# A change to a kernel

A Trainium2 kernel in raw Bass. Each change is traced through the code before it is run; then its result is given, and at the end why.

## The inputs

From the reference program:

~~~python
kernel_name = 'mk_macaron_d1_jaxref_r4_9a4957'
~~~

The reference program's inputs, by name, type and shape:

~~~text
L0_attn_x: float32 [4, 1024, 256]
L0_attn_ln_w: float32 [256]
L0_attn_ln_b: float32 [256]
L0_attn_W_in: float32 [256, 1120]
L0_attn_conv_w: float32 [4, 1, 544]
L0_attn_conv_b: float32 [544]
L0_attn_A_log: float32 [64]
L0_attn_Dp: float32 [64]
L0_attn_dt_bias: float32 [64]
L0_attn_rms_w: float32 [512]
L0_attn_W_out: float32 [512, 256]
L0_ffn_router_w: float32 [8, 256]
L0_ffn_w1: float32 [8, 256, 512]
L0_ffn_w2: float32 [8, 512, 256]
~~~

## The kernel

This version passes the check below. Parts that the changes do not touch are left out, as marked.

~~~python
import math
from contextlib import ExitStack
import concourse.bass as bass
from concourse import mybir
F32, F16 = mybir.dt.float32, mybir.dt.float16
U32, I32 = mybir.dt.uint32, mybir.dt.int32
ALU = mybir.AluOpType
ACT = mybir.ActivationFunctionType
AX = mybir.AxisListType
ds = bass.ds
P = 128
B, T, D = 4, 1024, 256
E, HID = 8, 512
QT = P // B
NT = B * T // P
KD, KH = D // P, HID // P
CAP = B * T + P
NS = 2 * NT + E
WSCALE = 64.0
EPS = 1e-5
# ... lines 21 to 45 stand in the diff
    def at(self, tile):
        self.base, self.n = tile * self.per + self.before * self.per, 0
    def link(self, ins):
        self.n += 1
        ins.then_inc(self.sem, 1)
        self.eng.wait_ge(self.sem, self.base + self.n)
    def done(self):
        assert self.n == self.per, (self.n, self.per)
def build(nc, a, out):
    with ExitStack() as ctx:
        def sb(name, shape, dt=F32):
            return ctx.enter_context(nc.sbuf_tensor(name, shape, dt))
# ... lines 58 to 60 left out
        X = sb("X", [P, NT * D])
        w1 = {h: sb(f"w1{h}", [P, E * KD * HID], F16) for h in "hl"}
        w2 = {h: sb(f"w2{h}", [P, E * KH * D], F16) for h in "hl"}
        rw = sb("rw", [P, KD * E])
        cst = sb("cst", [P, C_OFF[-1]])
        cst16 = sb("cst16", [P, 3 * P], F16)
        def const(i, n=None):
            return cst[:, C_OFF[i]:C_OFF[i] + (n or C_W[i])]
        ident = const(C_ID)
        ident16, before16, ones16 = (cst16[:, i * P:(i + 1) * P] for i in range(3))
        mv = sb("mv", [P, 2 * NT])
# ... lines 72 to 79 stand in the diff
            n = cols * (1 if dt != F16 else 0) or cols // 2
            at, used[0] = used[0], used[0] + n
            assert used[0] <= ARENA, used[0]
# ... lines 83 to 89 stand in the diff
        ix = [sb(f"ix{p}", [P, E], U32) for p in range(2)]
        ixf = [sb(f"ixf{p}", [P, 2]) for p in range(2)]
        oh = [sb(f"oh{p}", [P, 2 * E]) for p in range(2)]
        ohb = [sb(f"ohb{p}", [P, E], F16) for p in range(2)]
        ohacc = [sb(f"ohacc{p}", [P, E], F16) for p in range(2)]
        dm = [sb(f"dm{p}", [P, 1]) for p in range(2)]
        ed = [sb(f"ed{p}", [P, 1]) for p in range(2)]
        den = [sb(f"den{p}", [P, 2]) for p in range(2)]
        rk = [sb(f"rk{p}", [P, E]) for p in range(2)]
# ... lines 99 to 111 stand in the diff
        nti = sb("nti", [P, E], I32)
# ... lines 113 to 126 stand in the diff
        hh = [carve(HID, F16) for p in range(HB)]
        hl = [carve(HID, F16) for p in range(HB)]
# ... lines 129 to 136 stand in the diff
        R = [carve(NH * QT) for p in range(2)]
        bd = carve(NH * B * HP)
        wz = sb("wz", [P, KD * DI])
# ... lines 140 to 142 left out
        wo = sb("wo", [P, NB * D])
        vec = sb("vec", [P, V_OFF[-1]])
        negA = sb("negA", [P, NH])
        xm = sb("xm", [P, D])
        xn = sb("xn", [P, D])
        xnT = [sb(f"xnT{p}", [P, D]) for p in range(2)]
        U = [sb(f"U{p}", [P, (NB + 1) * B * (QT + DC - 1)]) for p in range(2)]
        cv = sb("cv", [P, (NB + 1) * P])
        th = sb("th", [P, (NB + 1) * P])
        bm = sb("bm", [B * DS_, P])
        cm = [sb(f"cm{p}", [B * DS_, P]) for p in range(2)]
        bt = [sb(f"bt{p}", [P, B * DS_]) for p in range(2)]
        cbr = sb("cbr", [P, QT])
        cb = [sb(f"cb{p}", [P, QT]) for p in range(2)]
# ... lines 157 to 162 left out
        dd = sb("dd", [B * DS_, NH])
        Hs = sb("Hs", [B * DS_, DI])
# ... lines 165 to 171 left out
        GT = carve(DI)
        xd = carve(DI)
# ... lines 174 to 177 left out
        def S(name):
            if name not in s:
                s[name] = sem(name)
            return s[name]
        def hold(eng, name):
# ... lines 183 to 188 stand in the diff
        ov = out.rearrange("b (k t) d -> k b t d", t=QT)
        NCHUNK = E * KD * HID // 2048
        def sync_load(sp):
            sp.dma_start(cst[:, :], a["consts"]).then_inc(S("const_in"), 16)
            sp.dma_start(cst16[:, :], a["consts16"]).then_inc(S("const_in"), 16)
            sp.dma_start(rw[:, :], a["router"].rearrange("(c p) e -> p c e", p=P)).then_inc(S("const_in"), 16)
            for b in range(B):
                sp.dma_start(X[b * QT:(b + 1) * QT, :].rearrange("t (k d) -> t k d", d=D),
                             a["x"][b].rearrange("(k t) d -> t k d", t=QT)).then_inc(S("x_in"), 16)
# ... lines 198 to 200 left out
            for v in views:
                for c in range(NCHUNK):
                    if n >= 2:
                        sp.wait_ge(S("stage_used"), n - 1)
                    for j in range(2):
                        sp.dma_start(stage[n % 2][:, j * 1024:(j + 1) * 1024].rearrange("p (c h) -> p c h", c=v[0].shape[1]),
                                     v[2 * c + j]).then_inc(S(f"stage_in{n % 2}"), 16)
                    n += 1
        def split_weights(dve, act):
            n = 0
            for w in (w1, w2):
                for c in range(NCHUNK):
                    hi, lo = (w[h][:, c * 2048:(c + 1) * 2048] for h in "hl")
                    if act:
                        act.wait_ge(S(f"stage_in{n % 2}"), 32 * (n // 2 + 1))
                        act.activation(hi, stage[n % 2][:, :], ACT.Copy, scale=WSCALE).then_inc(S("high_done"), 1)
                    else:
                        dve.wait_ge(S("high_done"), n + 1)
                        dve.scalar_tensor_tensor(out=lo, in0=stage[n % 2][:, :], scalar=WSCALE, in1=hi,
                                                 op0=ALU.mult, op1=ALU.subtract).then_inc(S("stage_used"), 1)
                    n += 1
        def stats(dve, r):
            ch = Chain(dve, S("stats_chain"), 3, r * NT)
            with dve.Fori(0, NT // 2) as i:
                for p in range(2):
                    k = i * 2 + p
                    ch.at(k)
                    ch.link(dve.bn_stats(st[p][:, :], Xk(k)))
                    hold(dve, "dve")
                    ch.link(dve.bn_aggr(mv1[p][:, :], st[p][:, :]))
                    ch.link(dve.tensor_copy(row(mv, k, 2), mv1[p][:, :]))
                    ch.done()
            v = mv[:, :].rearrange("p (k two) -> p k two", two=2)[:, :, 1]
            dve.tensor_scalar(var[:, :], v, EPS, None, ALU.add).then_inc(S("var"), 1)
        def pool_rstd(pool, r):
# ... lines 236 to 246 stand in the diff
            if r == 0:
                dve.sem_inc(S("xh_free"), 2)
            def norm(k, p):
                dve.wait_ge(S("xh_free"), k + 1 + r * RUN["xh_free"])
                dve.tensor_scalar(xh[p][:, :], Xk(k), row(mv, k, 2)[:, 0:1], row(rstd, k, 1),
                                  ALU.subtract, ALU.mult).then_inc(S("xh"), 1)
            def low(k, q):
                p = q % 2
                dve.wait_ge(S("hi"), k + 1 + r * RUN["hi"])
                dve.tensor_tensor(drow[q][:, D:2 * D], xh[p][:, :], drow[q][:, 0:D], ALU.subtract)\
                    .then_inc(S("lo"), 1)
            def choose(k, q, more=True):
                p = q % 2
                ch.at(k)
                dve.wait_ge(S("logit_ps"), k + 1 + r * RUN["logit_ps"])
                ch.link(dve.tensor_copy(lg[p][:, :], banks[2 + p][:, 0:E]))
                hold(dve, "dve")
                ch.link(dve.max(out=mx[p][:, :], in_=lg[p][:, :]))
                dve.tensor_tensor(dm[p][:, :], mx[p][:, 1:2], mx[p][:, 0:1], ALU.subtract).then_inc(S("dm"), 1)
                hold(dve, "dve")
                ch.link(dve.max_index(ix[p][:, :], mx[p][:, :], lg[p][:, :]))
                ch.link(dve.tensor_copy(ixf[p][:, :], ix[p][:, 0:2]))
                for j in range(2):
                    ch.link(dve.tensor_scalar(oh[p][:, j * E:(j + 1) * E], const(C_IOTA), ixf[p][:, j:j + 1], None,
                                              ALU.is_equal))
                dve.tensor_tensor(ohb[p][:, :], oh[p][:, 0:E], oh[p][:, E:2 * E], ALU.add).then_inc(S("ohb"), 1)
                if more:
                    low(k + 1, (q + 1) % NROW)
                dve.wait_ge(S("ohb"), k + 1 + r * RUN["ohb"])
                dve.wait_ge(S("ohacc"), k + 1 + r * RUN["ohacc"])
                dve.wait_ge(S("rank_ps"), k + 1 + r * RUN["rank_ps"])
                dve.tensor_tensor(ohacc[1 - p][:, :], ohacc[p][:, :], ohb[p][:, :], ALU.add)\
                    .then_inc(S("ohacc"), 1)
                ch.link(dve.tensor_tensor(rk[p][:, :], banks[4 + p][:, 0:E], const(C_ECAP), ALU.add))
                ch.link(dve.tensor_tensor_reduce(junk[:, 0:E], rk[p][:, :], oh[p][:, 0:E], 1.0, 0.0, ALU.mult,
                                                 ALU.add, slotf[p][:, 0:1]))
# ... lines 283 to 290 stand in the diff
                ch.link(dve.reciprocal(row(wts, k * 2, 1), den[p][:, 0:1]))
                ch.link(dve.tensor_tensor(wts[:, ds(k * 2 + 1, 1)], row(wts, k * 2, 1), ed[p][:, :], ALU.mult))
                ch.done()
            def step(i, q):
                norm(i * NROW + q + 1, (q + 1) % 2)
                choose(i * NROW + q, q)
            norm(0, 0)
            low(0, 0)
            with dve.Fori(0, NT // NROW - 1) as i:
                for q in range(NROW):
                    step(i, q)
            for q in range(NROW - 1):
                step(NT // NROW - 1, q)
            choose(NT - 1, NROW - 1, False)
            dve.wait_ge(S("count_ps"), 1 + r * RUN["count_ps"])
            c2 = Chain(dve, S("table_chain"), TABLE_STEPS, r)
            c2.at(0)
            c2.link(dve.tensor_copy(cnt[:, :], banks[4][:, 0:E]))
            c2.link(dve.tensor_tensor(pade[:, :], cnt[:, :], const(C_ECAP), ALU.add))
            c2.link(dve.tensor_scalar(pade[:, :], pade[:, :], const(C_TRI), None, ALU.add))
            c2.link(dve.tensor_copy(padi[:, :], pade[:, :]))
            dve.sem_inc(S("pad"), 1)
            c2.link(dve.tensor_scalar(ntf[:, 0:E], cnt[:, :], float(P - 1), None, ALU.add))
            c2.link(dve.tensor_copy(nti[:, :], ntf[:, 0:E]))
            c2.link(dve.tensor_scalar(nti[:, :], nti[:, :], int(math.log2(P)), None, ALU.arith_shift_right))
            c2.link(dve.tensor_copy(ntf[:, 0:E], nti[:, :]))
            c2.link(dve.tensor_copy(cum[:, 0:1], ntf[:, 0:1]))
# ... lines 318 to 345 stand in the diff
                act.sem_inc(S("drow_free"), NROW)
            def rows(k, q):
                p = q % 2
# ... lines 349 to 354 stand in the diff
                act.wait_ge(S("lo"), k + 1 + r * RUN["lo"])
                act.wait_ge(S("hi"), k + 1 + r * RUN["hi"])
                act.sem_inc(S("xh_free"), 1)
            def ratio(k, q):
                act.wait_ge(S("dm"), k + 1 + r * RUN["dm"])
                act.activation(ed[q % 2][:, :], dm[q % 2][:, :], ACT.Exp).then_inc(S("ed"), 1)
            def step(i, q):
                k = i * NROW + q
                rows(k + 1, (q + 1) % NROW)
                ratio(k, q)
                used(k + 1)
            rows(0, 0)
            used(0)
            with act.Fori(0, NT // NROW - 1) as i:
                for q in range(NROW):
                    step(i, q)
            for q in range(NROW - 1):
                step(NT // NROW - 1, q)
            ratio(NT - 1, NROW - 1)
        def route_pe(pe, r):
            pe.wait_ge(S("const_in"), 48)
            def logits(k, p):
                pe.wait_ge(S("xh"), k + 1 + r * RUN["xh"])
# ... lines 378 to 380 left out
                pe.wait_ge(S("xt"), k + 1 + r * RUN["xt"])
# ... lines 382 to 385 left out
            def ranks(k, p):
                pe.wait_ge(S("ohb"), k + 1 + r * RUN["ohb"])
                pe.wait_ge(S("ohacc"), k + 1 + r * RUN["ohacc"])
                pe.matmul(banks[4 + p][:, 0:E], before16, ohb[p][:, :], start=True, stop=False)
                pe.matmul(banks[4 + p][:, 0:E], ones16, ohacc[p][:, :], start=False, stop=True)\
                    .then_inc(S("rank_ps"), 1)
            logits(0, 0)
            with pe.Fori(0, NT // 2 - 1) as i:
# ... lines 394 to 399 left out
            pe.wait_ge(S("ohacc"), NT + 1 + r * RUN["ohacc"])
            pe.wait_ge(S("slot"), NT + r * RUN["slot"])
            pe.matmul(banks[4][:, 0:E], ones16, ohacc[0][:, :], start=True, stop=True).then_inc(S("count_ps"), 1)
        def route_pool(pool, r):
            if r == 0:
                pool.sem_inc(S("scat_free"), NROW)
            def sent(i, q):
                pool.wait_ge(S(f"scat_{q}"), i * 32 + 32 + r * RUN["scat"])
                pool.sem_inc(S("scat_free"), 1)
                pool.sem_inc(S("drow_free"), 1)
            def send(i, q):
# ... lines 411 to 416 stand in the diff
                                            drow[q][:, :], None).then_inc(S(f"scat_{q}"), 16)
                if q >= 2:
                    sent(i, q - 2)
                elif not isinstance(i, int):
                    sent(i - 1, q + 2)
            for q in range(NROW):
                send(0, q)
            with pool.Fori(1, NT // NROW) as i:
                for q in range(NROW):
                    send(i, q)
# ... lines 427 to 449 stand in the diff
            base = {}
            def expert(t):
                if t % PACK == 0:
                    w = t // PACK
                    words[w] = pe.value_load(octi[0:1, w:w + 1], min_val=0, max_val=E ** PACK - 1)
                e = (words[t // PACK] >> (3 * (t % PACK))) & (E - 1)
                base[t] = pe.snap(e * (KD * HID), min_val=0, max_val=(E - 1) * KD * HID)
            def turn(t):
                n = r * NS + t
                pe.wait_ge(S(f"xin_{t % XIN}"), 16 * (t // XIN + 1 + r * (NS // XIN)))
                if n >= 2:
                    pe.wait_ge(S("xth"), n - 1)
                for c in range(4):
                    m = pe.transpose(banks[t % 2].bitcast(F16)[:, c * P:(c + 1) * P], xin[t % XIN][:, c * P:(c + 1) * P],
                                     ident16)
                m.then_inc(S("turned"), 1)
            def up(t):
# ... lines 467 to 471 left out
                for m in range(KH):
                    o = banks[2 + t % 2][:, m * P:(m + 1) * P]
                    for c in range(KD):
                        hi, lo = x[:, c * P:(c + 1) * P], x[:, (KD + c) * P:(KD + c + 1) * P]
                        for n_, (w, v) in enumerate((("h", hi), ("h", lo), ("l", hi))):
                            mm = pe.matmul(o, w1[w][:, ds(base[t] + (c * HID + m * P), P)], v,
                                           start=c == 0 and n_ == 0, stop=c == KD - 1 and n_ == 2)
                mm.then_inc(S("up"), 1)
            def down(t):
                n = r * NS + t
                pe.wait_ge(S("hl"), n + 1)
                if n >= 2:
                    pe.wait_ge(S("ysb"), n - 1)
# ... lines 485 to 499 left out
        def experts_act(act, r):
# ... lines 501 to 511 left out
            def yout(t):
                n = r * NS + t
                act.wait_ge(S("down"), n + 1)
                if t >= YB or r:
                    act.wait_ge(S(f"yst_{t % YB}"), 16 * (t // YB) + r * YST)
                act.activation(ysb[t % YB][:, :], banks[4 + t % 2][:, 0:D], ACT.Copy).then_inc(S("ysb"), 1)
# ... lines 518 to 522 left out
        def experts_dve(dve, r):
            def take(t):
                n = r * NS + t
                dve.wait_ge(S("turned"), n + 1)
# ... lines 527 to 532 stand in the diff
                if n >= 2:
                    dve.wait_ge(S("hl"), n - 1)
                dve.tensor_tensor(hq[t % 2][:, :], hr[t % 2][:, :], hr[t % 2][:, :], ALU.mult).then_inc(S("hq"), 1)
# ... lines 536 to 539 left out
                dve.tensor_tensor(hl[t % HB][:, :], hq[t % 2][:, :], hh[t % HB][:, :], ALU.subtract).then_inc(S("hl"), 1)
            take(0)
            for t in range(NS):
# ... lines 543 to 574 stand in the diff
            return ap.unsqueeze(2).to_broadcast([ap.shape[0], NH, n])
        def by_head(ap):
            return ap.rearrange("p (h e) -> p h e", h=NH)
        def taps(p, lo, n):
            return U[p][:, :].rearrange("p (j b t) -> p j b t", b=B, t=QT + DC - 1)[:, :, :, lo:lo + n]
        def mamba_load(sp):
            for t, name in ((wz, "wz"), (wx, "wx"), (wbc, "wbc"), (wdt, "wdt"), (wo, "wo")):
                sp.dma_start(t[:, :].rearrange("p (c n) -> p c n", n=a[name].shape[1]),
                             a[name].rearrange("(c p) n -> p c n", p=P)).then_inc(S("m_in"), 16)
            sp.dma_start(vec[:, :], a["vectors"]).then_inc(S("m_in"), 16)
        def pipeline(eng, turn):
# ... lines 586 to 589 left out
            with eng.Fori(1, NT // 2 - 1) as n:
# ... lines 591 to 594 left out
            turn(NT, "D")
        def after(eng, name, count):
            if not isinstance(count, int) or count > 0:
                eng.wait_ge(S(name), count)
# ... lines 599 to 601 left out
        GRP = NH // 4 * QT
        def mamba_dve(dve):
# ... lines 604 to 609 left out
            ca = Chain(dve, S("m_chain_a"), 8)
            cb_ = Chain(dve, S("m_chain_b"), 15)
            ce = Chain(dve, S("m_chain_e"), 3)
            cd = Chain(dve, S("m_chain_d"), 2)
# ... lines 614 to 622 stand in the diff
                hold(dve, "dve")
                ca.link(dve.bn_aggr(ma[:, 6:8], ma[:, 0:6]))
                dve.tensor_scalar(ma[:, 8:9], ma[:, 7:8], EPS, None, ALU.add).then_inc(S("m_va"), 1)
            def norm(k, p):
                dve.wait_ge(S("m_ra"), k + 1)
                ca.link(dve.tensor_scalar(xm[:, :], Xk(k), ma[:, 6:7], ma[:, 9:10], ALU.subtract, ALU.mult))
                ca.link(dve.bn_stats(mb[:, 0:6], xm[:, :]))
                hold(dve, "dve")
                ca.link(dve.bn_aggr(mb[:, 6:8], mb[:, 0:6]))
                dve.tensor_scalar(mb[:, 8:9], mb[:, 7:8], EPS, None, ALU.add).then_inc(S("m_vb"), 1)
            def norm2(k, p):
                ca.link(dve.tensor_tensor(Xk(k), Xk(k), xm[:, :], ALU.add))
                ca.done()
                dve.wait_ge(S("m_rb"), k + 1)
                dve.tensor_scalar(xn[:, :], xm[:, :], mb[:, 6:7], mb[:, 9:10], ALU.subtract, ALU.mult)\
                    .then_inc(S("m_xn"), 1)
            def dt_in(k, p):
                dve.wait_ge(S("m_dtp"), k + 1)
                dve.tensor_tensor(v, banks[0][:, 2 * P:2 * P + NH], vc(V_DTB), ALU.add).then_inc(S("m_v"), 1)
# ... lines 642 to 644 left out
            def dt_out(k, p):
                cb_.at(k)
                dve.wait_ge(S("m_e"), k + 1)
                cb_.link(dve.tensor_scalar(den_, e_, 2.0, None, ALU.add))
# ... lines 649 to 676 left out
            def silu(k, p):
# ... lines 678 to 682 left out
                dve.tensor_tensor(bm[:, :], th[0:n, NB * P:], const(C_HALF)[0:n, :], ALU.mult).then_inc(S("m_g"), 1)
                dve.tensor_tensor(cm[p][:, :], th[n:2 * n, NB * P:], const(C_HALF)[n:2 * n, :], ALU.mult)\
                    .then_inc(S("m_g"), 1)
            def cbs(k, p):
# ... lines 687 to 689 left out
                dve.tensor_tensor(cb[p][:, :], cbr[:, :], const(C_QM), ALU.mult).then_inc(S("m_cb"), 1)
                dve.wait_ge(S("m_xs"), k + 1)
                ce.link(dve.tensor_tensor(by_head(dtx[p][:, :]), by_head(xs[p][:, :]), heads(dt_[p][:, :], HP), ALU.mult))
                dve.sem_inc(S("m_dtx"), 1)
                ce.done()
            def gate_in(k, p):
                dve.wait_ge(S("m_tz"), k + 1)
                dve.scalar_tensor_tensor(out=gz[p][:, :], in0=tz[:, :], scalar=1.0, in1=banks[3][:, :],
                                         op0=ALU.add, op1=ALU.mult).then_inc(S("m_gz"), 1)
# ... lines 699 to 705 left out
            def state(k, p):
                dve.wait_ge(S("m_sp"), k + 1)
                dve.wait_ge(S("m_Hd"), k + 1)
                dve.tensor_tensor(Hs[:, :], Hs[:, :], banks[7][0:B * DS_, :], ALU.add).then_inc(S("m_state"), 1)
# ... lines 710 to 720 left out
            def finish(k, p):
# ... lines 722 to 725 left out
                dve.sem_inc(S("m_x"), 1)
                cd.done()
            def turn(i, parts, odd=None):
# ... lines 729 to 735 left out
                if "D" in parts:
# ... lines 737 to 749 left out
                if "D" in parts:
# ... lines 751 to 756 left out
                    dt_out(i + 2, p)
                if "B" in parts:
                    cbs(i + 1, 1 - p)
# ... lines 760 to 780 stand in the diff
                pool.tensor_tensor(ap_out, ap_in, mhalf[:, 0:1], ALU.pow).then_inc(S(sem_out), 1)
            def history(k, p):
                pool.wait_ge(S("m_U"), k) if not isinstance(k, int) or k else pool.wait_ge(S("m_hist_set"), 1)
                after(pool, "m_tap", (k - 1) * NTAP)
                hold(pool, "pool")
                for j in range(NB + 1):
                    m = pool.tensor_copy(taps(p, 0, DC - 1)[:, j], taps(1 - p, QT, DC - 1)[:, j])
                m.then_inc(S("m_hist"), 1)
            def exponents(k, p):
                pool.wait_ge(S("m_a"), k + 1)
                after(pool, "m_intra", (k - 1) * 2)
                hold(pool, "pool")
                for g in range(4):
                    n = NH // 8
                    pairs = a_[p][:, (g // 2) * (NH // 2):(g // 2 + 1) * (NH // 2)].rearrange("p (x r) -> p r x", x=2)
                    pool.tensor_tensor(R[p][:, g * GRP:(g + 1) * GRP].rearrange("p (r x t) -> p r x t", x=2, t=QT),
                                       pairs[:, g % 2 * n:(g % 2 + 1) * n].unsqueeze(3).to_broadcast([P, n, 2, QT]),
                                       const(C_QM).unsqueeze(1).unsqueeze(1).to_broadcast([P, n, 2, QT]), ALU.mult)\
                        .then_inc(S("m_R"), 1)
            def state(k, p):
                pool.wait_ge(S("m_yi"), k + 1)
                hold(pool, "pool")
                pool.tensor_tensor(by_head(Hs[:, :]), by_head(Hs[:, :]), heads(dd[:, :], HP), ALU.mult)\
                    .then_inc(S("m_Hd"), 1)
            def skip_path(k, p):
                after(pool, "m_G", k)
                hold(pool, "pool")
                pool.tensor_tensor(by_head(xd[:, :]), by_head(xs[p][:, :]), heads(vc(V_DP), HP), ALU.mult)\
                    .then_inc(S("m_xd"), 1)
            def add_moved(k, p):
                pool.wait_ge(S("m_xd"), k + 1)
                pool.wait_ge(S("m_y2"), k * (16 * NMOVE) + 16 * NMOVE)
                hold(pool, "pool")
                pool.tensor_tensor(xd[:, :], xd[:, :], y2[:, :], ALU.add).then_inc(S("m_t1"), 1)
            def rms(k, p):
                pool.wait_ge(S("m_ss"), k + 1)
                hold(pool, "pool")
                pool.tensor_scalar(mss[:, 1:2], mss[:, 0:1], 1.0 / DI, 4.0 * EPS, ALU.mult, ALU.add)\
                    .then_inc(S("m_ms"), 1)
                power("m_ms", "m_rr", mss[:, 1:2], mss[:, 2:3], k)
# ... lines 821 to 827 stand in the diff
                if "C" in parts:
                    state(i, p)
                if "A" in parts:
                    power("m_va", "m_ra", ma[:, 8:9], ma[:, 9:10], i + 2)
                if "D" in parts:
# ... lines 833 to 835 left out
                if "D" in parts:
# ... lines 837 to 841 left out
        def mamba_sync(sp):
            def move(k):
                after(sp, "m_t1", k)
                for j in range(4):
                    if j % 2 == 0:
                        sp.wait_ge(S("m_y1"), k * 2 + (j // 2 + 1))
# ... lines 848 to 856 stand in the diff
            act.activation(negA[:, :], negA[:, :], ACT.Exp).then_inc(S("m_expA"), 1)
            def normed(k, p):
                act.wait_ge(S("m_xT"), k + 1)
# ... lines 860 to 863 left out
            def channels(k, p):
                act.wait_ge(S("m_up"), k + 1)
                act.activation(taps(p, DC - 1, QT)[:, 0:NB], banks[1][:, :].rearrange("p (j b t) -> p j b t", b=B, t=QT),
                               ACT.Copy).then_inc(S("m_U1"), 1)
                act.activation(taps(p, DC - 1, QT)[:, NB], banks[2][:, 0:P].rearrange("p (b t) -> p b t", t=QT),
                               ACT.Copy).then_inc(S("m_U"), 1)
            def out_of_heads(k, p, g):
                after(act, "m_y2", k * (16 * NMOVE))
                act.wait_ge(S("m_intra"), k * 2 + (g + 1))
                for n in range(2):
                    for x in range(2):
                        j = 2 * g + x
                        o = y1[j * QT:(j + 1) * QT, :].rearrange("t (b r e) -> t r b e", b=B, e=HP)
                        u = banks[6 + n][j * QT:(j + 1) * QT, :].rearrange("t (r x b e) -> t r x b e", x=2, b=B, e=HP)
                        m = act.activation(o[:, n * 8:(n + 1) * 8], u[:, :, x], ACT.Copy)
                m.then_inc(S("m_y1"), 1)
            def turn(i, parts, odd=None):
                p = parity(i, odd)
                if "C" in parts:
                    act.wait_ge(S("m_ep"), i + 1)
                    act.activation(ee[:, :], banks[0][:, 0:2 * NH], ACT.Exp)
                    act.activation(dd[:, :], banks[0][0:B * DS_, 2 * NH:3 * NH], ACT.Exp).then_inc(S("m_ee"), 1)
# ... lines 886 to 921 left out
                if "B" in parts:
                    act.wait_ge(S("m_xsp"), i + 2)
                    after(act, "m_xd", i)
                    act.activation(xs[1 - p][:, :], banks[4][:, :], ACT.Copy, scale=0.5).then_inc(S("m_xs"), 1)
            pipeline(act, turn)
        def mamba_pe(pe):
# ... lines 928 to 960 left out
            def state(k, p):
                pe.wait_ge(S("m_yi"), k + 1)
                pe.wait_ge(S("m_dtxw"), k + 1)
                pe.matmul(banks[7][0:B * DS_, :], bt[p][:, :], dtxw[:, :], start=True, stop=True).then_inc(S("m_sp"), 1)
# ... lines 965 to 1007 left out
            def turned_channels(k, p):
# ... lines 1009 to 1013 left out
                n = B * DS_
# ... lines 1015 to 1018 left out
            def turn(i, parts, odd=None):
# ... lines 1020 to 1026 left out
                if "D" in parts:
# ... lines 1028 to 1030 left out
                if "D" in parts:
# ... lines 1032 to 1036 left out
                if "A" in parts:
                    project_in(i + 2, p)
                if "C" in parts:
                    intra(i, p, 1)
# ... lines 1041 to 1055 stand in the diff
            sync_load(sp)
            mamba_load(sp)
# ... lines 1058 to 1064 stand in the diff
            route_act(act, 0)
            experts_act(act, 0)
# ... lines 1067 to 1072 stand in the diff
            route_pool(pool, 0)
            experts_store(pool, 0)
            mamba_pool(pool)
# ... lines 1076 to 1082 stand in the diff
            stats(dve, 0)
            split_weights(dve, None)
            route_dve(dve, 0)
# ... lines 1086 to 1098 left out
def constants():
    import numpy as np
    p = np.arange(P)[:, None]
    q = np.arange(P)[None, :]
    same = p // QT == q // QT
    parts = {
        C_ID: p == q,
        C_INC: same & (p <= q),
        C_GT: same & (p > q),
        C_BLK: p // QT == (np.arange(B * DS_)[None, :] // DS_),
        C_HALF: 0.5 * (p % (B * DS_) // DS_ == q // QT),
        C_QM: p % QT <= np.arange(QT)[None, :],
        C_BM: p // QT == np.arange(B)[None, :],
        C_IOTA: np.broadcast_to(np.arange(E)[None, :], (P, E)),
        C_ECAP: np.broadcast_to(CAP * np.arange(E)[None, :], (P, E)),
# ... lines 1114 to 1119 stand in the diff
    return np.ascontiguousarray(c32), c16
def kernel(**inputs):
    import numpy as np
    import concourse.bacc as bacc
    from concourse.bass_utils import run_bass_kernel_spmd
    g = {k.replace("L0_", ""): np.asarray(v) for k, v in inputs.items()}
    c32, c16 = constants()
    W = g["attn_W_in"]
    channels = np.concatenate([np.arange(DI), DI + np.arange(2 * DS_).reshape(2, 1, DS_).repeat(B, 1).ravel()])
    cw = g["attn_conv_w"][:, 0, channels].reshape(DC, NB + 1, P).transpose(2, 1, 0).reshape(P, -1)
    cbias = g["attn_conv_b"][channels].reshape(NB + 1, P).T
    rows = [np.broadcast_to(g[n], (P, NH)) for n in ("attn_dt_bias", "attn_Dp", "attn_A_log")]
    vectors = np.concatenate([g["attn_ln_w"].reshape(KD, P).T, g["attn_ln_b"].reshape(KD, P).T, cw, cbias,
                              g["attn_rms_w"].reshape(NB, P).T] + rows, axis=1)
    arrays = {
        "x": g["attn_x"], "router": g["ffn_router_w"].T, "w1": g["ffn_w1"], "w2": g["ffn_w2"],
        "wz": W[:, 0:DI], "wx": W[:, DI:2 * DI],
        "wbc": W[:, 2 * DI:][:, np.arange(2 * DS_).reshape(2, 1, DS_).repeat(B, 1).ravel()],
# ... lines 1138 to 1140 left out
    arrays = {k: np.ascontiguousarray(v) for k, v in arrays.items()}
    nc = bacc.Bacc("TRN2", target_bir_lowering=False, num_devices=1)
    a = {k: nc.dram_tensor(f"in_{k}", v.shape, mybir.dt.from_np(v.dtype), kind="ExternalInput").ap()
         for k, v in arrays.items()}
    out = nc.dram_tensor("out", (B, T, D), F32, kind="ExternalOutput").ap()
# ... lines 1146 to 1148 left out
~~~

## The check

Each version is built for the chip and then run in the instruction-level simulator with its race detector on. The run must end, and the outputs must be finite and agree with the reference within bounds. A version can fail by a data race, a semaphore race, a deadlock, NaN or inf, wrong values, a read of memory that it has not written, or a refusal by the build. The simulator fills memory that was never written with NaN and refuses most reads of bytes that still belong to an earlier tile. The race detector takes semaphore waits and drains, with what follows from them, as order. Queue order serves between TensorE's matmuls and transposes, except in the row-tile case below; on another engine it does not order a compute instruction's write after an earlier compute instruction's read, whatever the distance. It also counts as data races, when nothing orders them, two engines on one PSUM bank and 32-partition quadrant, reads included; two matmuls from different row tiles of one tiling mode into one bank and quadrant; and two Pool instructions in which different Q7 cores both read or both write the same 16 partitions, the cores being counted from each operand's start partition. A wait on an engine's compute instruction covers its earlier compute instructions. Most reads of SBUF or PSUM bytes last written under another tensor's name are refused, padding included.

## Change 1, to the kernel above

~~~diff
--- before.py
+++ after.py
@@ -21,25 +21,28 @@
 DI, DS_, DC, NH = 512, 16, 4, 64
 HP = DI // NH
 NB = DI // P
-C_ID, C_INC, C_GT, C_BLK, C_HALF, C_QM, C_BM, C_IOTA, C_ECAP, C_TRI, C_TAB, C_OCT = range(12)
+C_ID, C_INC, C_GT, C_BLK, C_HALF, C_QM, C_BM, C_IOTA, C_ECAP, C_TRI, C_TAB, C_OCT, C_TOK = range(13)
 NROW = 4
 PACK = 8
 XIN, YB, HB = 4, 3, 3
+ROW = 2 * D + 6
+SPARE = NS - 2 * NT
+NIDX, NYL = 12, 8
 ARENA = 8 * 1024
 CLAMP = -110.0
 DOWN = 2.0 ** -20
 A_LOG_MAX = 88.0
-C_W = [P, P, P, B * DS_, P, QT, B, E, E, 1, NS, NS]
+C_W = [P, P, P, B * DS_, P, QT, B, E, E, 1, NS, NS, 2 * (NT + 1)]
 C_OFF = [sum(C_W[:i]) for i in range(len(C_W) + 1)]
 V_LNW, V_LNB, V_CW, V_CB, V_RMS, V_DTB, V_DP, V_AL = range(8)
 V_W = [KD, KD, (NB + 1) * DC, NB + 1, NB, NH, NH, NH]
 V_OFF = [sum(V_W[:i]) for i in range(len(V_W) + 1)]
-RUN = dict.fromkeys(("var", "rstd", "count_ps", "pad", "table", "slots"), 1)
+RUN = dict.fromkeys(("var", "rstd", "count_ps", "pad", "table"), 1)
 RUN |= dict.fromkeys(("xh", "xh_free", "hi", "lo", "logit_ps", "dm", "ohb", "rank_ps", "scat_free", "ed", "xt_ps", "xt",
-                      "slot", "drow_free", "yg_free", "gi"), NT)
-RUN |= {"ohacc": NT + 1, "padded": 16 * E, "scat": 32 * NT // NROW, "yg": 16 * NT, "xnew": 0}
+                      "slot", "tok", "drow_free"), NT)
+RUN |= {"ohacc": NT + 1, "padded": 16 * E, "scat": 32 * NT // NROW}
 YST = 16 * (NS // YB)
-TABLE_STEPS = 46
+TABLE_STEPS = 26
 class Chain:
     def __init__(self, eng, sem, per_tile, before=0):
         self.eng, self.sem, self.per, self.before = eng, sem, per_tile, before
@@ -72,8 +75,8 @@
         var = sb("var", [P, NT])
         rstd = sb("rstd", [P, NT])
         mhalf = sb("mhalf", [P, NT])
-        disp = nc.dram_tensor("disp", (E * CAP, 2 * D), F16, kind="Internal").ap()
-        yrows = nc.dram_tensor("yrows", (NS * P, D), F32, kind="Internal").ap()
+        disp = nc.dram_tensor("disp", (E * CAP + SPARE * P, ROW), F16, kind="Internal").ap()
+        ychosen = nc.dram_tensor("ychosen", (2 * NT * P + 2 * P * NS, D), F32, kind="Internal").ap()
         arena = sb("arena", [P, ARENA])
         used = [0]
         def carve(cols, dt=F32, rows=P):
@@ -83,7 +86,7 @@
             v = arena[0:rows, at:at + n]
             return v if dt == F32 else v.bitcast(dt)
         xh = [carve(D) for p in range(2)]
-        drow = [carve(2 * D, F16) for p in range(NROW)]
+        drow = [carve(ROW, F16) for p in range(NROW)]
         xT = [carve(D) for p in range(2)]
         lg = [sb(f"lg{p}", [P, E]) for p in range(2)]
         mx = [sb(f"mx{p}", [P, E]) for p in range(2)]
@@ -99,13 +102,10 @@
         junk = sb("junk", [P, 2 * E])
         slotf = [sb(f"slotf{p}", [P, 2]) for p in range(2)]
         sloti = [sb(f"sloti{p}", [P, 2], U32) for p in range(NROW)]
-        slots = sb("slots", [P, 2 * NT], U32)
-        slotd = sb("slotd", [P, 2 * NT])
-        eidx = sb("eidx", [P, 2 * NT])
-        eadd = sb("eadd", [P, 2 * NT])
-        shift = sb("shift", [P, E])
+        didx = sb("didx", [P, NIDX], U32)
+        place = [sb(f"place{p}", [P, 1]) for p in range(2)]
         wts = sb("wts", [P, 2 * NT])
-        zrow = sb("zrow", [P, 2 * D], F16)
+        zrow = sb("zrow", [P, ROW], F16)
         cnt = sb("cnt", [P, E])
         pade = sb("pade", [P, E])
         padi = sb("padi", [P, E], U32)
@@ -113,14 +113,12 @@
         ntf = sb("ntf", [P, 2 * E])
         cum = sb("cum", [P, E])
         skip = sb("skip", [P, E])
-        tcl = sb("tcl", [1, NS])
-        past = sb("past", [1, NS * E])
-        tabf = sb("tabf", [1, 2 * NS])
+        tabf = sb("tabf", [P, 2 * NS])
         tabi = sb("tabi", [1, 2 * NS], I32)
         octf = sb("octf", [1, NS + NS // PACK])
         octi = sb("octi", [1, NS // PACK], I32)
         route_end = used[0]
-        xin = [carve(2 * D, F16) for p in range(XIN)]
+        xin = [carve(ROW, F16) for p in range(XIN)]
         xTh = [carve(4 * P, F16) for p in range(2)]
         hr = [carve(HID) for p in range(2)]
         hq = [carve(HID) for p in range(2)]
@@ -129,8 +127,10 @@
         ysb = [carve(D) for p in range(YB)]
         used[0] = route_end
         stage = [carve(2048) for p in range(2)]
-        gi = [sb(f"gi{p}", [P, 2], U32) for p in range(2)]
-        yg = [[sb(f"yg{p}{j}", [P, D]) for j in range(2)] for p in range(2)]
+        past = carve(NS * E)
+        used[0] = route_end
+        yl = [carve(2 * D) for p in range(NYL)]
+        yg = [sb(f"yg{p}", [P, 2 * D]) for p in range(2)]
         mv1 = [sb(f"mv1{p}", [P, 2]) for p in range(2)]
         st = [sb(f"st{p}", [P, 6]) for p in range(2)]
         used[0] = 0
@@ -183,6 +183,8 @@
             eng.sem_inc(S(f"held_{name}"), 1)
         def Xk(k):
             return X[:, ds(k * D, D)] if not isinstance(k, int) else X[:, k * D:(k + 1) * D]
+        def tail(t):
+            return t[:, 2 * D:ROW].bitcast(F32)
         def row(t, k, n):
             return t[:, ds(k * n, n)]
         xv = a["x"].rearrange("b (k t) d -> k b t d", t=QT)
@@ -236,11 +238,19 @@
             if r == 0:
                 pool.memset(mhalf[:, :], -0.5).then_inc(S("mhalf_set"), 1)
                 pool.memset(zrow[:, :], 0.0).then_inc(S("zrow_set"), 1)
+                pool.wait_ge(S("zrow_set"), 1)
+                pool.wait_ge(S("const_in"), 48)
+                hold(pool, "pool")
+                pool.tensor_copy(tail(zrow)[:, 0:2], const(C_TOK)[:, 2 * NT:]).then_inc(S("zrow_set"), 1)
+                pool.wait_ge(S("zrow_set"), 2)
+                hold(pool, "pool")
+                for i in range(SPARE):
+                    pool.dma_start(disp[E * CAP + i * P:E * CAP + (i + 1) * P, :], zrow[:, :]).then_inc(S("spare"), 16)
             pool.wait_ge(S("mhalf_set"), 1)
             pool.wait_ge(S("var"), 1 + r * RUN["var"])
             pool.tensor_tensor(rstd[:, :], var[:, :], mhalf[:, :], ALU.pow).then_inc(S("rstd"), 1)
         def route_dve(dve, r):
-            ch = Chain(dve, S("route_chain"), 14, r * NT)
+            ch = Chain(dve, S("route_chain"), 13, r * NT)
             dve.wait_ge(S("rstd"), 1 + r * RUN["rstd"])
             dve.memset(ohacc[0][:, :], 0.0).then_inc(S("ohacc"), 1)
             dve.wait_ge(S("const_in"), 48)
@@ -283,8 +293,7 @@
                 ch.link(dve.tensor_tensor_reduce(junk[:, E:2 * E], rk[p][:, :], oh[p][:, E:2 * E], 1.0, 0.0,
                                                  ALU.mult, ALU.add, slotf[p][:, 1:2]))
                 dve.wait_ge(S("scat_free"), k + 1 + r * RUN["scat_free"])
-                ch.link(dve.tensor_copy(row(slotd, k, 2), slotf[p][:, :]))
-                ch.link(dve.tensor_copy(row(eidx, k, 2), ixf[p][:, :]))
+                ch.link(dve.tensor_copy(tail(drow[q])[:, 2:3], ixf[p][:, 0:1]))
                 dve.tensor_copy(sloti[q][:, :], slotf[p][:, :]).then_inc(S("slot"), 1)
                 dve.wait_ge(S("ed"), k + 1 + r * RUN["ed"])
                 ch.link(dve.tensor_scalar(den[p][:, 0:1], ed[p][:, :], 1.0, 2.0 * WSCALE, ALU.add, ALU.mult))
@@ -318,28 +327,19 @@
             for e in range(1, E):
                 c2.link(dve.tensor_tensor(cum[:, e:e + 1], cum[:, e - 1:e], ntf[:, e:e + 1], ALU.add))
             c2.link(dve.tensor_scalar(skip[:, :], ntf[:, 0:E], -float(P), float(CAP), ALU.mult, ALU.add))
-            c2.link(dve.tensor_scalar(ntf[:, E:E + 1], cum[:, E - 1:E], -1.0, None, ALU.add))
-            c2.link(dve.tensor_scalar(tcl[:, :], cst[0:1, C_OFF[C_TAB]:C_OFF[C_TAB] + NS], ntf[0:1, E:E + 1], None, ALU.min))
             pv = past[:, :].rearrange("o (t e) -> o t e", e=E)
-            c2.link(dve.tensor_tensor(pv, tcl[:, :].unsqueeze(2).to_broadcast([1, NS, E]),
-                                      cum[0:1, :].unsqueeze(1).to_broadcast([1, NS, E]), ALU.is_ge))
-            c2.link(dve.tensor_reduce(tabf[:, 0:NS], pv, AX.X, ALU.add))
-            c2.link(dve.tensor_tensor(pv, pv, skip[0:1, :].unsqueeze(1).to_broadcast([1, NS, E]), ALU.mult))
+            c2.link(dve.tensor_tensor(pv, const(C_TAB).unsqueeze(2).to_broadcast([P, NS, E]),
+                                      cum[:, :].unsqueeze(1).to_broadcast([P, NS, E]), ALU.is_ge))
+            c2.link(dve.tensor_reduce(tabf[:, 0:NS], pv[:, :, 0:E - 1], AX.X, ALU.add))
+            c2.link(dve.tensor_tensor(pv, pv, skip[:, :].unsqueeze(1).to_broadcast([P, NS, E]), ALU.mult))
             c2.link(dve.tensor_reduce(tabf[:, NS:2 * NS], pv, AX.X, ALU.add))
-            c2.link(dve.scalar_tensor_tensor(out=tabf[:, NS:2 * NS], in0=tcl[:, :], scalar=float(P),
+            c2.link(dve.scalar_tensor_tensor(out=tabf[:, NS:2 * NS], in0=const(C_TAB), scalar=float(P),
                                              in1=tabf[:, NS:2 * NS], op0=ALU.mult, op1=ALU.add))
-            c2.link(dve.tensor_copy(tabi[:, :], tabf[:, :]))
-            c2.link(dve.tensor_tensor(octf[:, 0:NS], tabf[:, 0:NS], cst[0:1, C_OFF[C_OCT]:C_OFF[C_OCT] + NS], ALU.mult))
+            c2.link(dve.tensor_copy(tabi[:, :], tabf[0:1, :]))
+            c2.link(dve.tensor_tensor(octf[:, 0:NS], tabf[0:1, 0:NS], cst[0:1, C_OFF[C_OCT]:C_OFF[C_OCT] + NS], ALU.mult))
             c2.link(dve.tensor_reduce(octf[:, NS:], octf[:, 0:NS].rearrange("o (w j) -> o w j", j=PACK), AX.X, ALU.add))
             c2.link(dve.tensor_copy(octi[:, :], octf[:, NS:]))
             dve.sem_inc(S("table"), 1)
-            c2.link(dve.tensor_tensor(shift[:, :], cum[:, :], ntf[:, 0:E], ALU.subtract))
-            c2.link(dve.scalar_tensor_tensor(out=shift[:, :], in0=shift[:, :], scalar=float(P), in1=const(C_ECAP),
-                                             op0=ALU.mult, op1=ALU.subtract))
-            for e in range(E):
-                c2.link(dve.tensor_scalar(eadd[:, :], eidx[:, :], float(e), shift[:, e:e + 1], ALU.is_equal, ALU.mult))
-                c2.link(dve.tensor_tensor(slotd[:, :], slotd[:, :], eadd[:, :], ALU.add))
-            dve.tensor_copy(slots[:, :], slotd[:, :]).then_inc(S("slots"), 1)
             c2.done()
         def route_act(act, r):
             if r == 0:
@@ -349,6 +349,7 @@
                 act.wait_ge(S("xh"), k + 1 + r * RUN["xh"])
                 act.wait_ge(S("drow_free"), k + 1 + r * RUN["drow_free"])
                 act.activation(drow[q][:, 0:D], xh[p][:, :], ACT.Copy).then_inc(S("hi"), 1)
+                act.activation(tail(drow[q])[:, 0:2], row(const(C_TOK), k, 2), ACT.Copy).then_inc(S("tok"), 1)
                 act.wait_ge(S("xt_ps"), k + 1 + r * RUN["xt_ps"])
                 act.activation(xT[p][:, :], banks[p][:, 0:D], ACT.Copy).then_inc(S("xt"), 1)
             def used(k):
@@ -411,6 +412,7 @@
                 k = i * NROW + q
                 pool.wait_ge(S("slot"), k + 1 + r * RUN["slot"])
                 pool.wait_ge(S("lo"), k + 1 + r * RUN["lo"])
+                pool.wait_ge(S("tok"), k + 1 + r * RUN["tok"])
                 hold(pool, "pool")
                 for j in range(2):
                     pool.indirect_dma_start(disp, bass.IndirectOffsetOnAxis(ap=sloti[q][:, j:j + 1], axis=0),
@@ -427,23 +429,28 @@
             for q in (NROW - 2, NROW - 1):
                 sent(NT // NROW - 1, q)
             pool.wait_ge(S("pad"), 1 + r * RUN["pad"])
-            pool.wait_ge(S("zrow_set"), 1)
+            pool.wait_ge(S("zrow_set"), 2)
             for e in range(E):
                 pool.indirect_dma_start(disp, bass.IndirectOffsetOnAxis(ap=padi[:, e:e + 1], axis=0),
                                         zrow[:, :], None).then_inc(S("padded"), 16)
         def experts_sync(sp, r):
             sp.wait_ge(S("padded"), 16 * E + r * RUN["padded"])
             sp.wait_ge(S("table"), 1 + r * RUN["table"])
+            sp.wait_ge(S("spare"), 16 * SPARE)
             for t in range(NS):
                 n = r * NS + t
-                at = sp.value_load(tabi[0:1, NS + t:NS + t + 1], min_val=0, max_val=E * CAP - P)
+                at = sp.value_load(tabi[0:1, NS + t:NS + t + 1], min_val=0, max_val=E * CAP + (SPARE - 1) * P)
                 if t >= XIN:
                     sp.wait_ge(S("turned"), n - XIN + 1)
+                    sp.wait_ge(S("didx"), n - XIN + 1)
                 sp.dma_start(xin[t % XIN][:, :], disp[ds(at, P), :]).then_inc(S(f"xin_{t % XIN}"), 16)
         def experts_store(pool, r):
             for t in range(NS):
+                pool.wait_ge(S("didx"), r * NS + t + 1)
                 pool.wait_ge(S("ysb"), r * NS + t + 1)
-                pool.dma_start(yrows[t * P:(t + 1) * P, :], ysb[t % YB][:, :]).then_inc(S(f"yst_{t % YB}"), 16)
+                hold(pool, "pool")
+                pool.indirect_dma_start(ychosen, bass.IndirectOffsetOnAxis(ap=didx[:, t % NIDX:t % NIDX + 1], axis=0),
+                                        ysb[t % YB][:, :], None).then_inc(S(f"yst_{t % YB}"), 16)
         def experts_pe(pe, r):
             pe.wait_ge(S("table"), 1 + r * RUN["table"])
             words = {}
@@ -527,6 +534,14 @@
                 if n >= 2:
                     dve.wait_ge(S("up"), n - 1)
                 dve.tensor_copy(xTh[t % 2][:, :], banks[t % 2].bitcast(F16)[:, 0:4 * P]).then_inc(S("xth"), 1)
+                if t >= NIDX:
+                    dve.wait_ge(S(f"yst_{t % YB}"), 16 * ((t - NIDX) // YB + 1) + r * YST)
+                x = tail(xin[t % XIN])
+                dve.tensor_scalar(place[t % 2][:, :], x[:, 2:3], tabf[:, t:t + 1], x[:, 0:1],
+                                  ALU.not_equal, ALU.add).then_inc(S("place"), 1)
+                dve.wait_ge(S("place"), n + 1)
+                dve.scalar_tensor_tensor(out=didx[:, t % NIDX:t % NIDX + 1], in0=x[:, 1:2], scalar=float(2 * P * t),
+                                         in1=place[t % 2][:, :], op0=ALU.mult, op1=ALU.add).then_inc(S("didx"), 1)
             def low(t):
                 n = r * NS + t
                 dve.wait_ge(S("hr"), n + 1)
@@ -543,32 +558,26 @@
                 if t + 1 < NS:
                     take(t + 1)
                 low(t)
-        def combine_pool(pool, r):
+        def chosen(k):
+            return ychosen[ds(k * (2 * P), 2 * P), :].rearrange("(p j) d -> p (j d)", j=2)
+        def all_stored(eng, r):
             for p in range(YB):
-                pool.wait_ge(S(f"yst_{p}"), YST + r * YST)
-            pool.wait_ge(S("slots"), 1 + r * RUN["slots"])
-            with pool.Fori(0, NT // 2) as i:
-                for p in range(2):
-                    k = i * 2 + p
-                    pool.wait_ge(S("yg_free"), k + 1 + r * RUN["yg_free"])
-                    hold(pool, "pool")
-                    pool.tensor_copy(gi[p][:, :], row(slots, k, 2)).then_inc(S("gi"), 1)
-                    pool.wait_ge(S("gi"), k + 1 + r * RUN["gi"])
-                    hold(pool, "pool")
-                    for j in range(2):
-                        pool.indirect_dma_start(yg[p][j][:, :], None, yrows,
-                                                bass.IndirectOffsetOnAxis(ap=gi[p][:, j:j + 1], axis=0))\
-                            .then_inc(S(f"yg_{p}"), 16)
+                eng.wait_ge(S(f"yst_{p}"), YST + r * YST)
+        def combine_sync(sp, r):
+            all_stored(sp, r)
+            for k in range(NT):
+                if k >= NYL:
+                    sp.wait_ge(S("yl_used"), k - NYL + 1)
+                sp.dma_start(yl[k % NYL], chosen(k)).then_inc(S(f"yl_{k % NYL}"), 16)
         def combine_dve(dve, r):
-            with dve.Fori(0, NT // 2) as i:
-                for p in range(2):
-                    k = i * 2 + p
-                    dve.wait_ge(S(f"yg_{p}"), i * 32 + 32 + r * RUN["yg"])
-                    for j in range(2):
-                        dve.scalar_tensor_tensor(out=Xk(k), in0=yg[p][j][:, :], scalar=wts[:, ds(k * 2 + j, 1)],
-                                                 in1=Xk(k), op0=ALU.mult, op1=ALU.add).then_inc(S("xnew"), 1)
-                        dve.wait_ge(S("xnew"), k * 2 + (j + 1) + r * RUN["xnew"])
-                    dve.sem_inc(S("yg_free"), 1)
+            for k in range(NT):
+                y = yl[k % NYL]
+                dve.wait_ge(S(f"yl_{k % NYL}"), 16 * (k // NYL + 1))
+                dve.scalar_tensor_tensor(out=Xk(k), in0=y[:, 0:D], scalar=row(wts, 2 * k, 1), in1=Xk(k),
+                                         op0=ALU.mult, op1=ALU.add).then_inc(S("xhalf"), 1)
+                dve.wait_ge(S("xhalf"), k + 1)
+                dve.scalar_tensor_tensor(out=Xk(k), in0=y[:, D:2 * D], scalar=row(wts, 2 * k + 1, 1), in1=Xk(k),
+                                         op0=ALU.mult, op1=ALU.add).then_inc(S("yl_used"), 1)
         def vc(i, j=0, n=None):
             return vec[:, V_OFF[i] + j:V_OFF[i] + j + (n or V_W[i])]
         def heads(ap, n):
@@ -614,9 +623,9 @@
             v, nab, e_, den_, s_, s2, q, l = (dv[:, n * NH:(n + 1) * NH] for n in range(8))
             def combine(k, p):
                 ca.at(k)
-                dve.wait_ge(S(f"yg_{p}"), k * 16 + (32 - 16 * p))
+                dve.wait_ge(S(f"yg_{p}"), k * 8 + (16 - 8 * p))
                 for j in range(2):
-                    ca.link(dve.scalar_tensor_tensor(out=Xk(k), in0=yg[p][j][:, :], scalar=wts[:, ds(k * 2 + j, 1)],
+                    ca.link(dve.scalar_tensor_tensor(out=Xk(k), in0=yg[p][:, j * D:(j + 1) * D], scalar=wts[:, ds(k * 2 + j, 1)],
                                                      in1=Xk(k), op0=ALU.mult, op1=ALU.add))
                 dve.sem_inc(S("yg_free"), 1)
                 ca.link(dve.bn_stats(ma[:, 0:6], Xk(k)))
@@ -760,21 +769,8 @@
             pipeline(dve, turn)
         def mamba_pool(pool):
             pool.wait_ge(S("m_in"), 16 * 6)
-            pool.wait_ge(S("slots"), 1)
-            for p in range(YB):
-                pool.wait_ge(S(f"yst_{p}"), YST)
+            all_stored(pool, 0)
             pool.memset(taps(1, QT, DC - 1), 0.0).then_inc(S("m_hist_set"), 1)
-            pool.sem_inc(S("yg_free"), 2)
-            def gather(k, p):
-                pool.wait_ge(S("yg_free"), k + 1)
-                hold(pool, "pool")
-                pool.tensor_copy(gi[p][:, :], row(slots, k, 2)).then_inc(S("gi"), 1)
-                pool.wait_ge(S("gi"), k + 1)
-                hold(pool, "pool")
-                for j in range(2):
-                    pool.indirect_dma_start(yg[p][j][:, :], None, yrows,
-                                            bass.IndirectOffsetOnAxis(ap=gi[p][:, j:j + 1], axis=0))\
-                        .then_inc(S(f"yg_{p}"), 16)
             def power(sem_in, sem_out, ap_in, ap_out, k):
                 pool.wait_ge(S(sem_in), k + 1)
                 hold(pool, "pool")
@@ -821,7 +817,6 @@
             def turn(i, parts, odd=None):
                 p = parity(i, odd)
                 if "A" in parts:
-                    gather(i + 2, p)
                     history(i + 2, p)
                 if "D" in parts:
                     skip_path(i - 1, 1 - p)
@@ -848,9 +843,22 @@
                     for b in range(B):
                         sp.dma_start(y2[b * QT:(b + 1) * QT, j * P:(j + 1) * P], y1[j * QT:(j + 1) * QT, b * P:(b + 1) * P])\
                             .then_inc(S("m_y2"), 16)
+            def load(k, p):
+                after(sp, "yg_free", k - 1)
+                sp.dma_start(yg[p][:, :], chosen(k)).then_inc(S(f"yg_{p}"), 16)
+            all_stored(sp, 0)
+            load(0, 0)
+            load(1, 1)
+            load(2, 0)
             move(0)
-            with sp.Fori(1, NT) as k:
-                move(k)
+            load(3, 1)
+            move(1)
+            with sp.Fori(1, NT // 2 - 1) as i:
+                for p in range(2):
+                    load(i * 2 + (2 + p), p)
+                    move(i * 2 + p)
+            move(NT - 2)
+            move(NT - 1)
         def mamba_act(act):
             act.wait_ge(S("m_in"), 16 * 6)
             act.wait_ge(S("m_alog"), 1)
@@ -1041,15 +1049,15 @@
                 if "B" in parts:
                     turned_channels(i + 1, 1 - p)
             pipeline(pe, turn)
-        def store_out(sp, r):
-            for g in range(4):
-                n = NT // 4
-                sp.wait_ge(S("xnew"), 2 * n * (g + 1))
+        def store_out(act):
+            n = 4
+            for g in range(NT // n):
+                act.wait_ge(S("yl_used"), n * (g + 1))
                 for b in range(B):
-                    sp.dma_start(out[b].rearrange("(k t) d -> t k d", t=QT)[:, g * n:(g + 1) * n, :],
-                                 X[b * QT:(b + 1) * QT, g * n * D:(g + 1) * n * D].rearrange("t (k d) -> t k d", d=D))\
+                    act.dma_start(out[b].rearrange("(k t) d -> t k d", t=QT)[:, g * n:(g + 1) * n, :],
+                                  X[b * QT:(b + 1) * QT, g * n * D:(g + 1) * n * D].rearrange("t (k d) -> t k d", d=D))\
                         .then_inc(S("stored"), 16)
-            sp.wait_ge(S("stored"), 16 * B * 4)
+            act.wait_ge(S("stored"), 16 * B * (NT // n))
         block = ctx.enter_context(nc.Block())
         @block.sync
         def _(sp):
@@ -1058,7 +1066,7 @@
             experts_sync(sp, 0)
             mamba_sync(sp)
             experts_sync(sp, 1)
-            store_out(sp, 1)
+            combine_sync(sp, 1)
         @block.scalar
         def _(act):
             split_weights(None, act)
@@ -1067,6 +1075,7 @@
             mamba_act(act)
             route_act(act, 1)
             experts_act(act, 1)
+            store_out(act)
         @block.gpsimd
         def _(pool):
             pool_rstd(pool, 0)
@@ -1076,7 +1085,6 @@
             pool_rstd(pool, 1)
             route_pool(pool, 1)
             experts_store(pool, 1)
-            combine_pool(pool, 1)
         @block.vector
         def _(dve):
             dve.wait_ge(S("x_in"), 16 * B)
@@ -1114,6 +1122,8 @@
         C_TRI: p,
         C_TAB: np.broadcast_to(np.arange(NS)[None, :], (P, NS)),
         C_OCT: np.broadcast_to(float(E) ** (np.arange(NS)[None, :] % PACK), (P, NS)),
+        C_TOK: np.stack([2 * (p + P * np.arange(NT + 1)[None, :]), (p >= 0) & (np.arange(NT + 1)[None, :] == NT)],
+                        axis=2).reshape(P, -1),
     }
     c32 = np.concatenate([np.asarray(parts[i], np.float32) for i in range(len(C_W))], axis=1)
     c16 = np.concatenate([p == q, p < q, np.ones((P, P), bool)], axis=1).astype(np.float16)
~~~

### Trace

1. Hunks in order.
- Constants: `C_TOK` (66 columns), `ROW` = 518, `SPARE` = 72−64 = 8, `NIDX` 12, `NYL` 8, chain lengths 13 and 26.
- DRAM: `disp` gains 8·128 rows and 6 columns; `ychosen` replaces `yrows`.
- SBUF: `drow`, `xin`, `zrow` widen; `didx`, `place`, `yl` are new; `past` moves into the arena; `tabf` takes 128 partitions; `yg` becomes two [P, 512] tiles.
- `pool_rstd` fills the zero row's tail and the spare tiles.
- `route_dve` and `route_act` write row tails; the slot shift goes.
- Experts: DVE computes `didx`, Pool scatters to `ychosen`.
- Mamba: gathers leave Pool, SP loads `yg`.
- Run 1: SP loads `yl`, DVE adds, ACT stores.

2. Space. `ROW` in F16 carves 259 words. Route part: 512 + 1036 + 512 = 2060 words. Expert part, taking `hq` as 2·512: 2060 + 1036 + 512 + 1024 + 1024 + 768 + 768 + 768 = 7960 of 8192 words. `stage` ends at 6156, `past` at 6732, `yl` at 6156. Outside the arena, removed tensors outweigh additions. It fits.

3. Chain counts. The route chain loses `slotd` and `eidx` and gains the tail copy: 14 → 13. The table chain: 4 up to `padi`, 9 up to `cum[0]`, 7 more sums, `skip` = 17, then pv, reduce, mult, reduce, stt, tabi, oct, reduce, octi = 26. Both asserts hold.

4. Do the row tails arrive complete? Tail columns 0:2 are ACT's after `drow_free`, with `tok` incremented. Column 2 is DVE's after `scat_free` ≥ k+1, linked before `slot`. `send` waits `slot`, `lo` and now `tok`. Both free counters rise only after the two scatters of tile k−4 are awaited. ACT reads `cst` after `xh`, which DVE increments after `const_in` 48. The two engines write disjoint 4-byte words at offsets 1024 and 1032, so neither overwrites the other.

5. `zrow`: memset (`zrow_set` 1), wait, copy of the last `C_TOK` pair (8192+2p, 1), `zrow_set` 2, wait, then eight DMAs. Padding scatters wait for 2; SP waits `spare` ≥ 128, the full total. Could spare DMAs collide with scatters? Scatter rows stop below E·CAP (padding at most e·CAP+4096+127 = (e+1)·CAP−1), while spare rows start at E·CAP. Disjoint.

6. Table. Total tiles T lie between 64 and 71. For t ≥ T all eight skips add: 8·CAP − 128·T + 128·t = E·CAP + (t−T)·128, at most E·CAP + 7·128, inside `max_val`. The expert sum omits the eighth column, so it stays ≤ 7. `cnt` comes from a ones matmul, so it is identical on every partition and `tabf` is valid on all 128.

7. Index. `place` = (first ≠ e) + 2·token; `didx` = flag·256·t + place. A real row gives 2·token + j, j = 0 for the first choice. Padding gives 8192 + 2p + 256t + j; the maximum is 8192+254+18176+1 = 26623, the last of 26624 rows. Padding rows within a tile have distinct p, since fewer than 128 consecutive rows are taken. All integers are far below 2^24, which the Trainium skill gives as VectorE's exact range. `chosen(k)` puts rows 256k+2p and +1 on partition p, matching `wts` columns 2k, 2k+1. All 8192 rows are written before a read.

8. Does DVE reuse `place` safely? At t = 2, `place[0]` is rewritten after being read by `didx` of tile 0. Tile 1's `wait_ge(place, n+1)` is on an instruction queued after that read, and such a wait covers earlier instructions. `didx[:, 0]` at t = 12 waits `yst_0` ≥ 16, store 0's count; at t = 71 it waits `yst_2` ≥ 16·20, store 59's count. In run 1 the first 12 slots follow run 0's stores through `all_stored`, `yg_p` and DVE. Two stores never share a semaphore in flight: ACT waits 16·(t//3) before refilling `ysb`.

9. `xin` reuse: tile 4 waits `turned` ≥ 1 and `didx` ≥ 1, covering both readers. DVE's reads follow `turned`, after PE's `xin` wait. Cycle? take(12) needs store 0, already enabled by low(0). None.

10. Mamba loads. `yg_p` thresholds: k=0 16, k=1 16, k=2 32, k=3 32, k=31 256; each load adds 16, so they match. Load k waits `yg_free` ≥ k−1, combine(k−2) done. The loop covers loads 4..31 and moves 2..29; the last moves are 30, 31. Does load(3) behind move(0) block anything? move(0) needs turn 0's `m_y1`; combine(3) belongs to turn 1. load(4) follows move(1), which needs `m_t1` 1 and turn 1's `m_y1`; combine(4) is turn 2. Part of the pipeline prologue and Pool's D order is left out, but the printed indices leave no cycle.

11. The removed Pool block took the `slots` wait with it, now without a reader, and the `yst` waits, kept as `all_stored`. The initial `yg_free` increment of 2 goes with the shifted count.

12. `past` shares words with `hh` and `hl`. Run 0's experts start after `table`, sent after the chain waits. In run 1 its writes follow `count_ps`, `rstd` and `ed`, which trail PE's, Pool's and ACT's mamba work.

13. Final combine. SP waits every store of run 1, which follows all expert readers of the arena. `yl` slot 0 is reloaded at k=8 after `yl_used` ≥ 1; waits are 16 for k=0..7, up to 64 for k=31. The second add waits `xhalf` ≥ k+1. ACT stores four tiles at `yl_used` 4..32 and waits `stored` ≥ 512 = 16·4·8. Ends.

14. Operands. Tail views start on 4-byte boundaries, as the Trainium skill's element-alignment rule needs. Scalar pointers in the `place` op are all F32. Pool touches no PSUM.

15. Weighing: no fault found. The riskiest new access is the `didx` scatter, closed by the `didx` wait in `experts_store` and the `yst` wait before slot reuse. What remains is builder handling of dynamic slices of `const(C_TOK)` and left-out lines. The forecast is a pass.

Verdict before the run: it passes the check (chance of passing: 85 in 100).

### Result

The version passed the check.

## Why change 1 passed

A near version failed with a data race:

~~~text
RaceCondition: Single-core race (core 0)
WRITE(ychosen) without proper synchronization with prior op WRITE(ychosen) that updates yst_2 to 352, but this WRITE only waited on yst_2 >= 336. Both are SDMA packets (numbered per (queue, engine) ring, over the whole run, in the order their producers registered them): prior is packet #137 on SWDGE queue 0 (qPoolDynamic) engine 0; current is packet #138 on SWDGE queue 0 (qPoolDynamic) engine 0: same ring (engine 0), but no packet from #137 up to (not including) #138 carries DMB or WB, and a bit on the later packet itself orders nothing before it. Remedy: DMB or WB on the earlier packet (or on [cut]
[cut]
~~~

From that version to this one (the hunks that bear on the fault; 6 others are left out):

~~~diff
--- before.py
+++ after.py
@@ -26,5 +26,6 @@
 PACK = 8
 XIN, YB, HB = 4, 3, 3
-ROW = 2 * D + 4
+ROW = 2 * D + 6
+SPARE = NS - 2 * NT
 NIDX, NYL = 12, 8
 ARENA = 8 * 1024
@@ -75,6 +76,6 @@
         rstd = sb("rstd", [P, NT])
         mhalf = sb("mhalf", [P, NT])
-        disp = nc.dram_tensor("disp", (E * CAP, ROW), F16, kind="Internal").ap()
-        ychosen = nc.dram_tensor("ychosen", (2 * NT * P + 2 * P, D), F32, kind="Internal").ap()
+        disp = nc.dram_tensor("disp", (E * CAP + SPARE * P, ROW), F16, kind="Internal").ap()
+        ychosen = nc.dram_tensor("ychosen", (2 * NT * P + 2 * P * NS, D), F32, kind="Internal").ap()
         arena = sb("arena", [P, ARENA])
         used = [0]
@@ -241,5 +242,9 @@
                 pool.wait_ge(S("const_in"), 48)
                 hold(pool, "pool")
-                pool.tensor_copy(tail(zrow)[:, 0:1], const(C_TOK)[:, NT:NT + 1]).then_inc(S("zrow_set"), 1)
+                pool.tensor_copy(tail(zrow)[:, 0:2], const(C_TOK)[:, 2 * NT:]).then_inc(S("zrow_set"), 1)
+                pool.wait_ge(S("zrow_set"), 2)
+                hold(pool, "pool")
+                for i in range(SPARE):
+                    pool.dma_start(disp[E * CAP + i * P:E * CAP + (i + 1) * P, :], zrow[:, :]).then_inc(S("spare"), 16)
             pool.wait_ge(S("mhalf_set"), 1)
             pool.wait_ge(S("var"), 1 + r * RUN["var"])
@@ -323,13 +328,11 @@
                 c2.link(dve.tensor_tensor(cum[:, e:e + 1], cum[:, e - 1:e], ntf[:, e:e + 1], ALU.add))
             c2.link(dve.tensor_scalar(skip[:, :], ntf[:, 0:E], -float(P), float(CAP), ALU.mult, ALU.add))
-            c2.link(dve.tensor_scalar(ntf[:, E:E + 1], cum[:, E - 1:E], -1.0, None, ALU.add))
-            c2.link(dve.tensor_scalar(tcl[:, :], const(C_TAB), ntf[:, E:E + 1], None, ALU.min))
             pv = past[:, :].rearrange("o (t e) -> o t e", e=E)
-            c2.link(dve.tensor_tensor(pv, tcl[:, :].unsqueeze(2).to_broadcast([P, NS, E]),
+            c2.link(dve.tensor_tensor(pv, const(C_TAB).unsqueeze(2).to_broadcast([P, NS, E]),
                                       cum[:, :].unsqueeze(1).to_broadcast([P, NS, E]), ALU.is_ge))
-            c2.link(dve.tensor_reduce(tabf[:, 0:NS], pv, AX.X, ALU.add))
+            c2.link(dve.tensor_reduce(tabf[:, 0:NS], pv[:, :, 0:E - 1], AX.X, ALU.add))
             c2.link(dve.tensor_tensor(pv, pv, skip[:, :].unsqueeze(1).to_broadcast([P, NS, E]), ALU.mult))
             c2.link(dve.tensor_reduce(tabf[:, NS:2 * NS], pv, AX.X, ALU.add))
-            c2.link(dve.scalar_tensor_tensor(out=tabf[:, NS:2 * NS], in0=tcl[:, :], scalar=float(P),
+            c2.link(dve.scalar_tensor_tensor(out=tabf[:, NS:2 * NS], in0=const(C_TAB), scalar=float(P),
                                              in1=tabf[:, NS:2 * NS], op0=ALU.mult, op1=ALU.add))
             c2.link(dve.tensor_copy(tabi[:, :], tabf[0:1, :]))
@@ -434,7 +437,8 @@
             sp.wait_ge(S("padded"), 16 * E + r * RUN["padded"])
             sp.wait_ge(S("table"), 1 + r * RUN["table"])
+            sp.wait_ge(S("spare"), 16 * SPARE)
             for t in range(NS):
                 n = r * NS + t
-                at = sp.value_load(tabi[0:1, NS + t:NS + t + 1], min_val=0, max_val=E * CAP - P)
+                at = sp.value_load(tabi[0:1, NS + t:NS + t + 1], min_val=0, max_val=E * CAP + (SPARE - 1) * P)
                 if t >= XIN:
                     sp.wait_ge(S("turned"), n - XIN + 1)
@@ -533,6 +537,10 @@
                 if t >= NIDX:
                     dve.wait_ge(S(f"yst_{t % YB}"), 16 * ((t - NIDX) // YB + 1) + r * YST)
-                dve.tensor_scalar(didx[:, t % NIDX:t % NIDX + 1], tail(xin[t % XIN])[:, 1:2], tabf[:, t:t + 1],
-                                  tail(xin[t % XIN])[:, 0:1], ALU.not_equal, ALU.add).then_inc(S("didx"), 1)
+                x = tail(xin[t % XIN])
+                dve.tensor_scalar(place[t % 2][:, :], x[:, 2:3], tabf[:, t:t + 1], x[:, 0:1],
+                                  ALU.not_equal, ALU.add).then_inc(S("place"), 1)
+                dve.wait_ge(S("place"), n + 1)
+                dve.scalar_tensor_tensor(out=didx[:, t % NIDX:t % NIDX + 1], in0=x[:, 1:2], scalar=float(2 * P * t),
+                                         in1=place[t % 2][:, :], op0=ALU.mult, op1=ALU.add).then_inc(S("didx"), 1)
             def low(t):
                 n = r * NS + t
@@ -1115,5 +1123,6 @@
         C_TAB: np.broadcast_to(np.arange(NS)[None, :], (P, NS)),
         C_OCT: np.broadcast_to(float(E) ** (np.arange(NS)[None, :] % PACK), (P, NS)),
-        C_TOK: 2 * (p + P * np.arange(NT + 1)[None, :]),
+        C_TOK: np.stack([2 * (p + P * np.arange(NT + 1)[None, :]), (p >= 0) & (np.arange(NT + 1)[None, :] == NT)],
+                        axis=2).reshape(P, -1),
     }
     c32 = np.concatenate([np.asarray(parts[i], np.float32) for i in range(len(C_W))], axis=1)
~~~

The easiest place to break was two stores in flight naming the same `ychosen` row. `experts_store` waits for `didx` and `ysb`, not for the previous store. Until `all_stored` at the end of a run, `yst` is awaited only before a `ysb` buffer (three tiles on) or a `didx` column is reused. The Trainium skill says two DMAs on one queue or engine are not ordered, and the message says the same of packets #137 and #138.

In run 0, `yst_2` reaches 352 with store 65, the 22nd on it. The wait of 336 is the one ACT makes before filling tile 65's `ysb`. The later packet is likely store 66.

The near version allowed shared rows in two ways. `tcl` clamped tiles past the last to the last one, so they rewrote its rows; this is the likely pair. Also, every tile's padding shared the 256 rows after 8192.

Now surplus tiles read the spare `zrow` tiles, and `scalar=float(2 * P * t)`, multiplied by the padding flag, gives each tile its own 256 rows in `2 * NT * P + 2 * P * NS`. Real rows are unique by token and choice. So no store needs ordering against another of its run for its `ychosen` rows. The near version's repeats would write equal bytes, and its shared padding rows are never read, so chip harm looks unlikely (not run).

The trace in hindsight. The forecast was right. Step 7 decided it by deriving the index and its bound of 26623, but it never asked whether two stores in flight can share a row. Step 15 credits the `didx` and `yst` waits; the real protection is the 256t offset together with unclamped tiles.

Step 7 is false in "fewer than 128 consecutive rows are taken": a spare tile takes all 128, still with distinct p. The other counts recompute: 7960 words, 13 and 26 links, waits 16 and 320, loads 4 to 31, 512.

Step 2 took `hq` as 2·512, which the diff's context line shows. Steps 10 and 12 leaned on left-out mamba lines. The pass settles the doubt about dynamic slices of `const(C_TOK)` for the build and simulator only.

To carry over. When a change turns fixed-row stores into scatters whose completions are awaited only for buffer reuse, check that any two stores in flight name disjoint destination rows, with padding rows and surplus tiles included.
